# A change to a kernel

A Trainium2 kernel in raw Bass. Each change is traced through the code before it is run; then its result is given, and at the end why.

## The inputs

From the reference program:

~~~python
kernel_name = 'mk_gnn_resnorm_d4_gnn_r64_a70ec1'
~~~

The reference program's inputs, by name, type and shape:

~~~text
x: float32 [100000, 128]
src: int32 [25000]
dst: int32 [25000]
edge_type_3: int32 [25000]
L0_gnn_W: float32 [128, 128]
L0_gnn_b: float32 [128]
L1_gnn_W1: float32 [128, 128]
L1_gnn_b1: float32 [128]
L1_gnn_W2: float32 [128, 128]
L1_gnn_b2: float32 [128]
L2_gnn_W: float32 [128, 128]
L2_gnn_b: float32 [128]
L2_gnn_gamma: float32 [128]
L2_gnn_beta: float32 [128]
L3_gnn_relation_weights: float32 [3, 128, 128]
L3_gnn_lin_w: float32 [128, 128]
L3_gnn_lin_b: float32 [128]
L3_gnn_ln_gamma: float32 [128]
L3_gnn_ln_beta: float32 [128]
~~~

## The kernel

This version passes the check below. Parts that the changes do not touch are left out, as marked.

~~~python
import numpy as np
import concourse.bass as bass
from concourse import mybir
from concourse.alu_op_type import AluOpType as ALU
from contextlib import ExitStack
F32 = mybir.dt.float32
F16 = mybir.dt.float16
I32 = mybir.dt.int32
ACT = mybir.ActivationFunctionType
P = 128
N = 100000
D = 128
E = 25000
R = 3
G = 8
B = P * G
NB = -(-N // B)
NP = NB * B
LASTP = (N - (NB - 1) * B) // G
ED = G * D
# ... lines 21 to 33 stand in the diff
        def sb(name, shape, dt=F32):
            return ctx.enter_context(nc.sbuf_tensor(name, shape, dt))
        def sem(name):
            return ctx.enter_context(nc.semaphore(name))
        X = nc.dram_tensor("node_state", (NP, D), F32, kind="Internal").ap()
        Z = nc.dram_tensor("edge_sums", (NP + TRASH, D), F32, kind="Internal").ap()
        def batches(a, n):
            return a[0:n * B, :].rearrange("(b p g) f -> b p (g f)", p=P, g=G)
        Xb, Zb = batches(X, NB), batches(Z, NB)
        x_full, out_full = batches(x, NB - 1), batches(out, NB - 1)
        x_last = x[(NB - 1) * B:N, :].rearrange("(p g) f -> p (g f)", g=G)
        out_last = out[(NB - 1) * B:N, :].rearrange("(p g) f -> p (g f)", g=G)
        big = sb("big", [P, T * D])
# ... lines 47 to 61 stand in the diff
        b0B, b2B, blB, g4B, e4B = (sb(f"row_{n}", [P, D]) for n in ("b0", "b2", "bl", "gam4", "bet4"))
        b1C, b3C, g3C, e3C = (sb(f"col_{n}", [P, 1]) for n in ("b1", "b3", "gam3", "bet3"))
        bnA, bnB = sb("bn_scale", [P, 1]), sb("bn_shift", [P, 1])
        bna, bnb = sb("bn_scale_leaky", [P, 1]), sb("bn_shift_leaky", [P, 1])
        ident = sb("ident", [P, P])
        eps = sb("eps", [P, 1])
        raw = sb("edges_raw", [P, 3, T], I32)
        key = sb("edges_key", [P, 2, T])
        eidx = sb("edges_index", [P, 2, T], I32)
        row = sb("edges_row", [P, 2, T])
# ... lines 72 to 85 stand in the diff
        ohc = sb("onehot_col", [P, U, 2 * HC], F16)
        cS, cD = sb("rsqrt_deg_src", [P, 2 * HC]), sb("rsqrt_deg_dst", [P, 2 * HC])
        dg3, rd3 = sb("deg_in", [P, 2 * HC]), sb("recip_deg_in", [P, 2 * HC])
        norms = [dict(six=sb(f"bn_six_{i}", [P, U, G, 6]),
                      **{n: sb(f"{n}_{i}", [P, U, G]) for n in ("mean2", "diff", "var", "sd", "rs", "mean", "shift")})
                 for i in range(2)]
        bns = sb("bn_stats_all", [P, 2 * (NB - 1) + G, 6])
        bnm = sb("bn_mean_var", [P, 2])
        bnt = sb("bn_tmp", [P, 4])
        ps = ctx.enter_context(nc.psum_tensor("ps", [P, 8, 512], F32))
        def pair(i):
# ... lines 97 to 102 stand in the diff
            return table[:, bass.ds(b * G, G)].unsqueeze(2).to_broadcast([P, G, D])
        def per_feature(r):
            return r[:, :].unsqueeze(1).to_broadcast([P, G, D])
        def known(v):
            return isinstance(v, int)
# ... lines 108 to 136 stand in the diff
        N_CONST = 16 + 6
        pool_consts = sem("pool_consts")
        pchain = sem("pool_chain")
        keys_raw = sem("keys_raw")
        keys_padded = sem("keys_padded")
        prep = sem("vector_prep_chain")
        onehot = sem("onehot")
        hist_used = sem("hist_used")
        deg1 = sem("deg_plus_one")
        deg_sqrt = sem("deg_sqrt")
        wT_ps, wT_sb = sem("weights_T_psum"), sem("weights_T_sbuf")
        lat_chain, lat_table = sem("later_chain"), sem("later_table")
        prep_done = sem("prep_done")
        zeros_in = sem("trash_zeroed")
        deg_ready = sem("degrees_ready")
        targets = sem("scatter_indices_ready")
# ... lines 153 to 165 stand in the diff
            return dict(zl=zl, xl=xl, zs=zs, xs=xs, **{n: sem(f"{name}_{n}") for n in names.split()})
        p0 = node_pass("p0", "x_T xT_in proj biased z_out", xl=0, zs=0)
        p1 = node_pass("p1", "v ua dva var sd dvb x_out x_T xT_in proj z_out", zl=0, xl=1, zs=1, xs=0)
        p2 = node_pass("p2", "v x_T xT_in proj z_out", zl=1, zs=2)
# ... lines 170 to 173 left out
        p6 = node_pass("p6", "v xb dva var sd fin1 y gam ua var2 sd2 fin2 o_out", zl=5, xl=4, xs=3)
        fin_chain = [sem(f"fin_chain_{i}") for i in range(3)]
        bn_chain, bn_sd, bn_ready = sem("bn_chain"), sem("bn_sd"), sem("bn_ready")
        block = ctx.enter_context(nc.Block())
# ... lines 178 to 184 stand in the diff
        def after_p2(e):
            all_through(e, z_stored, p2["zs"])
        def after_p3(e):
            all_through(e, z_stored, p3["zs"])
            all_through(e, x_stored, p3["xs"])
        def after_p5(e):
            all_through(e, z_stored, p5["zs"])
            all_through(e, x_stored, p5["xs"])
        @block.sync
        def _(sp):
            for a, s in ((W0n, W0), (Wln, Wl), (W1s, W1), (W2s, W2), (W3s, W3)):
                sp.dma_start(a[:, :], s[:, :]).then_inc(consts_in, 16)
            sp.dma_start(Wrs[:, :].rearrange("i (r o) -> i r o", r=R),
                         Wr.rearrange("r i o -> i r o")).then_inc(consts_in, 16)
            for a, s in ((b0B, b0), (b2B, b2), (blB, bl), (g4B, gam4), (e4B, bet4)):
                sp.dma_start(a[:, :], s.unsqueeze(0).to_broadcast([P, D])).then_inc(consts_in, 16)
            for a, s in ((b1C, b1), (b3C, b3), (g3C, gam3), (e3C, bet3)):
                sp.dma_start(a[:, :], s.rearrange("(p o) -> p o", o=1)).then_inc(consts_in, 16)
            sp.wait_ge(raw_zero, 1)
# ... lines 204 to 210 stand in the diff
                    sp.dma_start(xin[0:LASTP, s, :], x_last).then_inc(xin_in[s], 16)
                else:
                    sp.dma_start(xin[:, s, :], (x_full if from_input else Xb)[b]).then_inc(xin_in[s], 16)
            def load_z(b, s, free):
                wait(sp, free, b - U + 1)
                sp.dma_start(zin[:, s, :], Zb[b]).then_inc(zin_in[s], 16)
            def load_steps(body):
                steps(sp, NB, 1, lambda t, s, live: body(t - 1, (s - 1) % U) if live(t - 1) else None)
            sp.wait_ge(prep_done, 1)
# ... lines 220 to 234 left out
            sp.wait_ge(bn_ready, 1)
# ... lines 236 to 248 left out
            sp.wait_ge(zeros_in, 16)
            all_through(sp, x_stored, p6["xs"])
        @block.gpsimd
        def _(pool):
            n = [0]
            def link(ins):
                n[0] += 1
                ins.then_inc(pchain, 1)
                pool.wait_ge(pchain, n[0])
# ... lines 258 to 267 stand in the diff
                last = nc.gpsimd.affine_select(out=key[:, i, :], in_=key[:, i, :], compare_op=ALU.is_ge,
                                               fill=float(N), base=E - 1, pattern=[[-1, T]], channel_multiplier=-T)
            last.then_inc(keys_padded, 1)
            def gather(layer, table, rows):
# ... lines 272 to 299 stand in the diff
                nc.gpsimd.tensor_tensor(g3(vv[:, s, :]), g3(zin[:, s, :]), per_node(table, b),
                                        ALU.mult).then_inc(q["v"], 1)
            def scale_out(q, b, s, table):
                pool.wait_ge(q["biased"], b + 1)
                nc.gpsimd.tensor_tensor(g3(zo[:, s, :]), g3(zo[:, s, :]), per_node(table, b),
                                        ALU.mult).then_inc(q["z_out"], 1)
            after_p0(pool)
            gather(0, 1, Z[:, :])
# ... lines 308 to 316 left out
            def p3_body(t, s, live):
                pool.wait_ge(zin_in[s], nth(p3["zl"], t, s))
                wait(pool, p3["x_out"], t - U + 1)
                nc.gpsimd.tensor_tensor(g3(vv[:, s, :]), g3(zin[:, s, :]), per_node(cD, t),
                                        ALU.mult).then_inc(p3["v_chain"], 1)
                pool.wait_ge(p3["v_chain"], t + 1)
                nc.gpsimd.tensor_tensor(g3(vv[:, s, :]), g3(vv[:, s, :]), per_feature(b2B),
                                        ALU.add).then_inc(p3["v"], 1)
# ... lines 325 to 329 left out
            def p5_body(t, s, live):
                if live(t - 12):
                    scale_out(p5, t - 12, s, dg3)
                if live(t - 3):
                    b, q = t - 3, (s - 3) % U
                    pool.wait_ge(p5["hT"], b + 1)
                    nc.gpsimd.tensor_tensor(hl[:, q, :], hl[:, q, :], vv[:, q, :], ALU.subtract).then_inc(p5["leaky"], 1)
# ... lines 337 to 342 left out
            def p6_body(t, s, live):
                if live(t - 4):
                    b, q = t - 4, (s - 4) % U
                    pool.wait_ge(p6["y"], b + 1)
                    nc.gpsimd.tensor_tensor(g3(zo[:, q, :]), g3(zo[:, q, :]), per_feature(g4B),
                                            ALU.mult).then_inc(p6["gam"], 1)
                if live(t - 4):
                    b, q = t - 4, (s - 4) % U
                    pool.wait_ge(xin_in[q], nth(p6["xl"], b, q))
                    nc.gpsimd.tensor_tensor(g3(xin[:, q, :]), g3(xin[:, q, :]), per_feature(e4B),
                                            ALU.add).then_inc(p6["xb"], 1)
# ... lines 354 to 357 left out
        def _(act):
            act.wait_ge(wT_ps, 1)
            nc.scalar.activation(W0s[:, :], ps[:, 6, 0:D], ACT.Copy)
            nc.scalar.activation(Wls[:, :], ps[:, 6, D:2 * D], ACT.Copy).then_inc(wT_sb, 1)
            act.wait_ge(deg1, 1)
            nc.scalar.activation(cS[:, :], cS[:, :], ACT.Sqrt).then_inc(deg_sqrt, 1)
            def evac(q, b, s, func, bias):
                act.wait_ge(q["x_T"], b + 1)
                wait(act, q["proj"], b - U + 1)
                if bias is None:
                    bank = 2 if q is p5 else s % 2
                    nc.scalar.activation(xT[:, s, :], pair_flat(bank), func).then_inc(q["xT_in"], 1)
                else:
                    nc.scalar.activation(xT[:, s, :], pair_flat(s % 2), func, bias=bias).then_inc(q["xT_in"], 1)
            def root(q, b, s, norm, var_sem, sd_sem, free):
                act.wait_ge(var_sem, b + 1)
                wait(act, free, b - U + 1)
                nc.scalar.activation(norm["sd"][:, s, :], norm["var"][:, s, :], ACT.Sqrt, bias=eps[:, 0:1],
                                     scale=1.0 / D).then_inc(sd_sem, 1)
            def project_out(q, b, s, table):
                act.wait_ge(q["proj"], b + 1)
                freed(act, z_stored, q["zs"], b, s)
                for g in range(G):
                    last = nc.scalar.activation(zo[:, s, g * D:(g + 1) * D], pair(2 + s % 2)[:, g, :], ACT.Copy,
                                                scale=table[:, bass.ds(b * G + g, 1)])
                last.then_inc(q["z_out"], 1)
            def store_z(q, b, s):
                act.wait_ge(q["z_out"], b + 1)
                act.dma_start(Zb[b], zo[:, s, :]).then_inc(z_stored[s], 16)
            def store_x(q, b, s):
                act.wait_ge(q["x_out"], b + 1)
# ... lines 389 to 424 stand in the diff
                if live(t):
                    evac(p0, t, s, ACT.Copy, None)
            act.wait_ge(prep_done, 1)
            steps(act, NB, 3, p0_body)
# ... lines 429 to 432 left out
            def mid(q, table):
                def body(t, s, live):
                    if live(t):
                        root(q, t, s, norms[0], q["var"], q["sd"], q["x_out"])
                    if live(t - 2):
                        evac(q, t - 2, (s - 2) % U, ACT.Copy, None)
                        store_x(q, t - 2, (s - 2) % U)
                    if live(t - 4):
                        project_out(q, t - 4, (s - 4) % U, table)
                        store_z(q, t - 4, (s - 4) % U)
# ... lines 443 to 464 left out
            def p5_body(t, s, live):
                if live(t - 9):
                    evac(p5, t - 9, (s - 9) % U, ACT.Copy, None)
                if live(t - 2):
                    b, q = t - 2, (s - 2) % U
                    act.wait_ge(p5["v_T"], b + 1)
                    wait(act, p5["h_back"], b - U + 1)
                    nc.scalar.activation(hl[:, q, :], pair_flat(0), ACT.Relu, bias=bnB[:, 0:1], scale=bnA[:, 0:1])
                    nc.scalar.activation(vv[:, q, :], pair_flat(0), ACT.Relu, bias=bnb[:, 0:1],
                                         scale=bna[:, 0:1]).then_inc(p5["hT"], 1)
# ... lines 475 to 484 left out
            def normalise(dst_, src_, norm, s):
                for g in range(G):
                    last = nc.scalar.activation(dst_[:, s, g * D:(g + 1) * D], src_[:, s, g * D:(g + 1) * D],
                                                ACT.Identity, bias=norm["shift"][:, s, g:g + 1],
                                                scale=norm["rs"][:, s, g:g + 1])
                return last
            def p6_body(t, s, live):
                if live(t - 3):
                    b, q = t - 3, (s - 3) % U
                    act.wait_ge(p6["fin1"], b + 1)
                    wait(act, p6["ua"], b - U + 1)
                    normalise(zo, vv, norms[0], q).then_inc(p6["y"], 1)
                if live(t - 8):
# ... lines 498 to 502 left out
                    if known(b) and b == NB - 1:
                        act.dma_start(out_last, xo[0:LASTP, q, :]).then_inc(x_stored[q], 16)
# ... lines 505 to 510 left out
            steps(act, NB, 8, p6_body)
        @block.vector
        def _(dve):
            n = [0]
            def link(ins):
                n[0] += 1
                ins.then_inc(prep, 1)
                dve.wait_ge(prep, n[0])
# ... lines 519 to 524 stand in the diff
            for r in range(R):
                nc.vector.tensor_scalar(typm[:, r, :], raw[:, 2, :], float(r), None, ALU.is_equal)
            dve.wait_ge(pool_consts, 1)
            nc.vector.tensor_copy(trash[:, :], trash_i[:, :])
            nc.vector.tensor_copy(ch[:, :], ci[:, :])
            dve.wait_ge(keys_padded, 1)
            link(nc.vector.tensor_copy(eidx[:, :, :], key[:, :, :]))
            nc.vector.tensor_scalar(tmpi[:, 0, :, :], eidx[:, :, :], 3, P - 1, ALU.logical_shift_right,
# ... lines 533 to 541 left out
            def one_hots(i):
                def body(t, s, live):
                    wait(dve, hist_used, i * T + t - U + 1)
                    nc.vector.tensor_scalar(ohp[:, s, :], ch[:, 0:P], row[:, i, bass.ds(t, 1)], None, ALU.is_equal)
                    nc.vector.tensor_scalar(ohc[:, s, :], ch[:, :], col[:, i, bass.ds(t, 1)], None,
                                            ALU.is_equal).then_inc(onehot, 1)
                steps(dve, T, 0, body)
                dve.wait_ge(hist_used, (i + 1) * T)
# ... lines 550 to 554 left out
            nc.vector.tensor_scalar(halves(cS), hist(0), 1.0, None, ALU.add).then_inc(deg1, 1)
            dve.wait_ge(deg_sqrt, 1)
            nc.vector.reciprocal(cS[:, :], cS[:, :]).then_inc(prep_done, 1)
            def dst_degrees():
                one_hots(1)
                nc.vector.tensor_scalar(halves(cD), hist(1), 1.0, None, ALU.add).then_inc(deg1, 1)
# ... lines 561 to 564 left out
            def scatter_indices(i):
                dve.wait_ge(lat_table, (i + 1) * NG)
                link(nc.vector.tensor_scalar(later[:, i, :], later[:, i, :], 1.0, None, ALU.min))
                link(nc.vector.tensor_tensor(tgt[:, :], trash[:, :], key[:, i, :], ALU.subtract))
                link(nc.vector.tensor_tensor(tgt[:, :], tgt[:, :], later[:, i, :], ALU.mult))
                link(nc.vector.tensor_tensor(tgt[:, :], tgt[:, :], key[:, i, :], ALU.add))
# ... lines 571 to 619 stand in the diff
                    last = nc.vector.bn_stats(six[:, s, g, :], a[:, g, :])
                last.then_inc(chain, 1)
                dve.wait_ge(chain, b * 3 + 1)
                nc.vector.tensor_tensor(diff[:, s, :], six[:, s, :, 1], six[:, s, :, 4], ALU.subtract)
                nc.vector.tensor_tensor(mean2[:, s, :], six[:, s, :, 1], six[:, s, :, 4], ALU.add)
                nc.vector.tensor_tensor(var[:, s, :], six[:, s, :, 2], six[:, s, :, 5], ALU.add).then_inc(chain, 1)
                dve.wait_ge(chain, b * 3 + 2)
                nc.vector.tensor_tensor(diff[:, s, :], diff[:, s, :], diff[:, s, :], ALU.mult)
                nc.vector.tensor_scalar(norm["mean"][:, s, :], mean2[:, s, :], 0.5, None, ALU.mult).then_inc(chain, 1)
                dve.wait_ge(chain, b * 3 + 3)
                nc.vector.scalar_tensor_tensor(out=var[:, s, :], in0=diff[:, s, :], scalar=D / 4.0, in1=var[:, s, :],
                                               op0=ALU.mult, op1=ALU.add).then_inc(done, 1)
            def norm_out(q, b, s, a=vv):
# ... lines 633 to 635 left out
                wait(dve, q["x_T"], b - U + 1)
                freed(dve, x_stored, q["xs"], b, s)
                dve.wait_ge(q["dvb"], b + 1)
                for g in range(G):
                    last = nc.vector.tensor_scalar(xo[:, s, g * D:(g + 1) * D], a[:, s, g * D:(g + 1) * D],
                                                   norm["mean"][:, s, g:g + 1], norm["rs"][:, s, g:g + 1],
                                                   ALU.subtract, ALU.mult)
                last.then_inc(q["x_out"], 1)
            def biased(q, b, s, bias, bank):
                dve.wait_ge(q["proj"], b + 1)
                freed(dve, z_stored, q["zs"], b, s)
                nc.vector.tensor_tensor(g3(zo[:, s, :]), pair(bank), per_feature(bias), ALU.add).then_inc(q["biased"], 1)
            def p0_body(t, s, live):
                biased(p0, t, s, b0B, 2 + s % 2)
                dve.wait_ge(p0["biased"], t + 1)
                nc.vector.tensor_tensor(g3(zo[:, s, :]), g3(zo[:, s, :]), per_node(cS, t), ALU.mult).then_inc(p0["z_out"], 1)
# ... lines 652 to 657 left out
            def p1_body(t, s, live):
                if live(t):
                    dve.wait_ge(p1["v"], t + 1)
                    dve.wait_ge(xin_in[s], nth(p1["xl"], t, s))
                    nc.vector.scalar_tensor_tensor(out=vv[:, s, :], in0=vv[:, s, :], scalar=0.0, in1=xin[:, s, :],
                                                   op0=ALU.max, op1=ALU.add).then_inc(p1["ua"], 1)
# ... lines 664 to 694 left out
            def p4_body(t, s, live):
                dve.wait_ge(p4["x_T"], t + 1)
                if known(t) and t == NB - 1:
                    for g in range(G):
                        last = nc.vector.bn_stats(bns[:, 2 * (NB - 1) + g, :], pair(s)[:, g, 0:LASTP])
                else:
                    for h in range(2):
                        last = nc.vector.bn_stats(bns[:, bass.ds(t * 2 + h, 1), :].rearrange("p a e -> p (a e)"),
# ... lines 703 to 746 left out
            def p6_body(t, s, live):
# ... lines 748 to 755 left out
                if live(t - 1):
                    b, q = t - 1, (s - 1) % U
                    dve.wait_ge(p6["v"], b + 1)
                    wait(dve, p6["fin1"], b - U + 1)
                    ln_stats(g3(vv[:, q, :]), b, q, norms[0], p6["dva"], p6["var"])
                if live(t - 5):
# ... lines 762 to 764 left out
                    wait(dve, p6["o_out"], b - U + 1)
                    nc.vector.tensor_tensor(xT[:, q, :], zo[:, q, :], xin[:, q, :], ALU.add).then_inc(p6["ua"], 1)
# ... lines 767 to 770 left out
        def _(pe):
# ... lines 772 to 774 left out
            nc.tensor.transpose(ps[:, 6, D:2 * D], Wln[:, :], ident[:, :]).then_inc(wT_ps, 1)
            def histogram(i):
                def count(t, s, first, final):
                    pe.wait_ge(onehot, i * T + t + 1)
                    for h in range(2):
                        last = nc.tensor.matmul(ps[:, 4 + 2 * i + h, 0:HC], ohp[:, s, :],
                                                ohc[:, s, h * HC:(h + 1) * HC], start=first, stop=final)
                    last.then_inc(hist_used, 1)
# ... lines 783 to 790 left out
            def key_rows(s, bank, done):
                for k in range(K):
                    last = nc.tensor.transpose(ps[:, bank, k * P:(k + 1) * P],
                                               kslot[:, s, k:k + 1].to_broadcast([P, P]), ident[:, :])
                last.then_inc(done, 1)
            pe.wait_ge(prep_done, 1)
            def transpose_batch(a, bank, done):
                for g in range(G):
                    last = nc.tensor.transpose(pair(bank)[:, g, :], a[:, g * D:(g + 1) * D], ident[:, :])
                last.then_inc(done, 1)
            def project(q, b, s, weight, bank, free, lag):
                pe.wait_ge(q["xT_in"], b + 1)
                wait(pe, free, b - lag + 1)
                for g in range(G):
                    last = nc.tensor.matmul(pair(bank)[:, g, :], xT[:, s, g * D:(g + 1) * D], weight[:, :],
                                            start=True, stop=True)
# ... lines 807 to 854 stand in the diff
                        a(t, s)
                        wait(pe, q["xT_in"], t - 2 + 1)
                        transpose_batch(ring(q)[:, s, :], s % 2, q["x_T"])
                    if live(t - 2):
                        project(q, t - 2, (s - 2) % U, weight, 2 + s % 2, free, 2)
                steps(pe, NB, 2, body)
            def ring(q):
                return xin if q is p0 else vv if q is p2 else xo
            plain(p0, lambda t, s: pe.wait_ge(xin_in[s], nth(p0["xl"], t, s)), W0s, p0["biased"])
# ... lines 864 to 879 left out
            def p4_body(t, s, live):
                pe.wait_ge(p4["v"], t + 1)
                wait(pe, p4["stats"], t - U + 1)
# ... lines 883 to 885 left out
            def p5_body(t, s, live):
                if live(t - 8):
                    pe.wait_ge(p5["x_out"], t - 8 + 1)
                    wait(pe, p5["xT_in"], t - 8)
# ... lines 890 to 892 left out
                if live(t - 4):
                    pe.wait_ge(p5["leaky"], t - 4 + 1)
                    wait(pe, p5["ua"], t - 4)
                    transpose_batch(hl[:, s, :], 1, p5["h_back"])
                if live(t - 1):
                    b, q = t - 1, (s - 1) % U
                    pe.wait_ge(p5["v"], b + 1)
                    wait(pe, p5["hT"], b)
# ... lines 901 to 922 left out
~~~

## The check

Each version is built for the chip and then run in the instruction-level simulator with its race detector on. The run must end, and the outputs must be finite and agree with the reference within bounds. A version can fail by a data race, a semaphore race, a deadlock, NaN or inf, wrong values, a read of memory that it has not written, or a refusal by the build. The simulator fills memory that was never written with NaN and refuses most reads of bytes that still belong to an earlier tile. The race detector takes semaphore waits and drains, with what follows from them, as order. Queue order serves between TensorE's matmuls and transposes, except in the row-tile case below; on another engine it does not order a compute instruction's write after an earlier compute instruction's read, whatever the distance. It also counts as data races, when nothing orders them, two engines on one PSUM bank and 32-partition quadrant, reads included; two matmuls from different row tiles of one tiling mode into one bank and quadrant; and two Pool instructions in which different Q7 cores both read or both write the same 16 partitions, the cores being counted from each operand's start partition. A wait on an engine's compute instruction covers its earlier compute instructions. Most reads of SBUF or PSUM bytes last written under another tensor's name are refused, padding included.

## Change 1, to the kernel above

~~~diff
--- before.py
+++ after.py
@@ -21,13 +21,16 @@
 T = -(-E // P)
 EFULL = E // T
 EREST = E - EFULL * T
-K = 4
+K = 2
 NG = T // K
-TRASH = K * P
+TT = 2 * K
+TRASH = TT * P
 HC = NB * G // 2
 U = 4
+UE = 8
+M = 4
 EPS = 1e-5
-assert T % K == 0 and LASTP * G + (NB - 1) * B == N and (T - EREST) > 0
+assert T % TT == 0 and LASTP * G + (NB - 1) * B == N and (T - EREST) > 0
 def build(nc, x, src, dst, edge_type, W0, b0, W1, b1, W2, b2, W3, b3, gam3, bet3, Wr, Wl, bl, gam4, bet4, out):
     ctx = ExitStack()
     with ctx:
@@ -47,15 +50,17 @@
         zin, xin, vv, xo, xT, zo = (big[:, i * U * ED:(i + 1) * U * ED].rearrange("p (s e) -> p s e", s=U)
                                     for i in range(6))
         messages = big[:, :].rearrange("p (g e) -> p g e", e=K * D)
-        gat = sb("gathered_rows", [P, U, K * D])
-        gatT = sb("gathered_rows_T", [P, 2, K * D])
-        relmsg = sb("relation_messages", [P, 2, K * D])
-        same = sb("same_target", [P, 2, K, K * P])
+        gat = sb("gathered_rows", [P, UE, K * D])
+        gatT = sb("gathered_rows_T", [P, M, K * D])
+        relmsg = sb("relation_messages", [P, M, K * D])
+        matrices = sb("same_target", [P, 2 * M * K * K * P])
+        same, carry = (matrices[:, i * M * K * K * P:(i + 1) * M * K * K * P].rearrange(
+            "p (a k e) -> p a k e", a=M, k=K) for i in range(2))
         sca = gat
-        hl = same[:, :, :, :].rearrange("p a k e -> p (a k e)").rearrange("p (s e) -> p s e", s=U)
-        gidx = sb("gather_index_slot", [P, U, K], I32)
-        sidx = sb("scatter_index_slot", [P, U, K], I32)
-        kslot = sb("key_slot", [P, U, K])
+        hl = matrices[:, :].rearrange("p (s e) -> p s e", s=U)
+        gidx = sb("gather_index_slot", [P, UE, K], I32)
+        sidx = sb("scatter_index_slot", [P, UE, K], I32)
+        kslot = sb("key_slot", [P, UE, K])
         W0n, Wln = sb("W0_natural", [P, D]), sb("Wl_natural", [P, D])
         W0s, W1s, W2s, W3s, Wls = (sb(f"weight_{n}", [P, D]) for n in ("0", "1", "2", "3", "l"))
         Wrs = sb("weight_relations", [P, R * D])
@@ -72,14 +77,16 @@
         col = sb("edges_col", [P, 2, T])
         tmpi = sb("tmp_int", [P, 2, 2, T], I32)
         later = sb("later_same_target", [P, 2, T])
-        latg = sb("later_slot", [P, U, 2, K])
+        final = sb("last_of_group", [P, 2, T])
+        latg = sb("later_slot", [P, M, 2, K])
+        latn = sb("later_next_slot", [P, M, K])
         sidxt = sb("scatter_index", [P, 2, T], I32)
         trash_i = sb("trash_int", [P, T], I32)
         trash = sb("trash", [P, T])
         tgt = sb("target", [P, T])
         typm = sb("type_mask", [P, R, T])
-        after = sb("after_mask", [P, P])
-        scr = sb("scratch", [P, K * P])
+        after_mask = sb("after_mask", [P, P])
+        scr = sb("scratch", [P, TT * P])
         ci = sb("column_int", [P, 2 * HC], I32)
         ch = sb("column_half", [P, 2 * HC], F16)
         ohp = sb("onehot_row", [P, U, P], F16)
@@ -97,6 +104,8 @@
             return ps[:, 2 * i:2 * i + 2, :].rearrange("p a (h f) -> p (a h) f", f=D)
         def pair_flat(i):
             return ps[:, 2 * i:2 * i + 2, :].rearrange("p a e -> p (a e)")
+        def sums_of(layer, q):
+            return ps[:, 2 if layer == 4 else 2 + q % 2, 0:K * D]
         def g3(a):
             return a.rearrange("p (g f) -> p g f", g=G)
         def per_node(table, b):
@@ -108,29 +117,36 @@
         def wait(eng, s, v):
             if not known(v) or v > 0:
                 eng.wait_ge(s, v)
-        def steps(eng, n, skew, body):
-            head = min(n, U * -(-(skew + U) // U))
-            rounds = (n - head) // U
+        def steps(eng, n, skew, body, slots=U):
+            head = min(n, slots * -(-(skew + slots) // slots))
+            rounds = (n - head) // slots
             for t in range(head):
-                body(t, t % U, lambda b: 0 <= b < n)
+                body(t, t % slots, lambda b: 0 <= b < n)
             if rounds:
                 with eng.Fori(0, rounds) as i:
-                    for u in range(U):
-                        body(i * U + (head + u), u, lambda b: True)
-            for t in range(head + rounds * U, n + skew):
-                body(t, t % U, lambda b: 0 <= b < n)
-        def nth(j, b, s, n=NB, unit=16):
-            return j * -(-(n - s) // U) * unit + (b - s) * (unit // U) + unit
-        def all_through(eng, ring, j, n=NB, unit=16):
-            for s in range(U):
-                eng.wait_ge(ring[s], (j + 1) * -(-(n - s) // U) * unit)
-        def freed(eng, ring, j, b, s, n=NB, unit=16):
-            if not known(b) or b >= U:
-                eng.wait_ge(ring[s], nth(j, b - U, s, n, unit))
+                    for u in range(slots):
+                        body(i * slots + (head + u), u, lambda b: True)
+            for t in range(head + rounds * slots, n + skew):
+                body(t, t % slots, lambda b: 0 <= b < n)
+        def nth(j, b, s, n=NB, unit=16, slots=U):
+            return j * -(-(n - s) // slots) * unit + (b - s) * (unit // slots) + unit
+        def all_through(eng, ring, j, n=NB, unit=16, slots=U):
+            for s in range(slots):
+                eng.wait_ge(ring[s], (j + 1) * -(-(n - s) // slots) * unit)
+        def freed(eng, ring, j, b, s, n=NB, unit=16, slots=U):
+            if not known(b) or b >= slots:
+                eng.wait_ge(ring[s], nth(j, b - slots, s, n, unit, slots))
         def group(layer, b, s):
-            return nth(layer, b, s, NG, 16 * K)
-        def sems(name):
-            return [sem(f"{name}_{s}") for s in range(U)]
+            return nth(layer, b, s, NG, 16 * K, UE)
+        def group_freed(eng, ring, layer, b, s):
+            freed(eng, ring, layer, b, s, NG, 16 * K, UE)
+        def all_groups(eng, ring, layer):
+            all_through(eng, ring, layer, NG, 16 * K, UE)
+        def at(layer):
+            return dict(targets=1, matrices=2, sums=4) if layer < 4 else dict(
+                gT=3, gT_in=4, targets=5, relations=5, matrices=6, first_type=6, other_types=7, sums=8)
+        def sems(name, slots=U):
+            return [sem(f"{name}_{s}") for s in range(slots)]
         zin_in, xin_in, z_stored, x_stored = sems("zin_in"), sems("xin_in"), sems("z_stored"), sems("x_stored")
         raw_zero = sem("raw_zero")
         consts_in = sem("consts_in")
@@ -153,13 +169,13 @@
         key_slot = sem("key_slot_in")
         begun = sem("indirect_group_begun")
         gidx_in = sem("gather_index_in")
-        gathered = sems("gathered")
+        gathered = sems("gathered", UE)
         keyR = sem("keyR")
         same_in = sem("same_in")
         grouped = sem("grouped")
         msg_in = sem("message_in")
         sca_in = sem("scatter_rows_in")
-        scattered = sem("scattered")
+        scattered = sems("scattered", UE)
         gatT_ps, gatT_sb, rel_ps, rel_in, rel_chain = (sem(n) for n in (
             "gatheredT_psum", "gatheredT_sbuf", "relations_psum", "relation_msg_in", "relation_chain"))
         def node_pass(name, names, zl=0, xl=0, zs=0, xs=0):
@@ -178,7 +194,7 @@
         def after_p0(e):
             all_through(e, z_stored, p0["zs"])
         def after_edges(e, layer):
-            e.wait_ge(scattered, 16 * T * (layer + 1))
+            all_groups(e, scattered, layer)
         def after_p1(e):
             all_through(e, z_stored, p1["zs"])
             all_through(e, x_stored, p1["xs"])
@@ -204,7 +220,7 @@
             for i, s in enumerate((src, dst, edge_type)):
                 sp.dma_start(raw[0:EFULL, i, :], s[0:EFULL * T].rearrange("(p t) -> p t", t=T)).then_inc(consts_in, 16)
                 sp.dma_start(raw[EFULL:EFULL + 1, i, 0:EREST], s[EFULL * T:E].unsqueeze(0)).then_inc(consts_in, 16)
-            sp.dma_start(Z[NP:NP + TRASH, :].rearrange("(p k) f -> p (k f)", k=K), scr[:, :]).then_inc(zeros_in, 16)
+            sp.dma_start(Z[NP:NP + TRASH, :].rearrange("(p k) f -> p (k f)", k=TT), scr[:, :]).then_inc(zeros_in, 16)
             def load_x(b, s, free, from_input):
                 wait(sp, free, b - U + 1)
                 if from_input and known(b) and b == NB - 1:
@@ -258,10 +274,10 @@
             link(nc.gpsimd.memset(ident[:, :], 0.0))
             link(nc.gpsimd.affine_select(out=ident[:, :], in_=ident[:, :], compare_op=ALU.not_equal, fill=1.0, base=0,
                                          pattern=[[-1, P]], channel_multiplier=1))
-            link(nc.gpsimd.memset(after[:, :], 1.0))
-            link(nc.gpsimd.affine_select(out=after[:, :], in_=after[:, :], compare_op=ALU.is_gt, fill=0.0,
+            link(nc.gpsimd.memset(after_mask[:, :], 1.0))
+            link(nc.gpsimd.affine_select(out=after_mask[:, :], in_=after_mask[:, :], compare_op=ALU.is_gt, fill=0.0,
                                          base=0, pattern=[[1, P]], channel_multiplier=-1))
-            nc.gpsimd.iota(trash_i[:, :], pattern=[[0, NG], [P, K]], base=NP, channel_multiplier=1)
+            nc.gpsimd.iota(trash_i[:, :], pattern=[[0, T // TT], [P, TT]], base=NP, channel_multiplier=1)
             nc.gpsimd.iota(ci[:, :], pattern=[[1, 2 * HC]], base=0, channel_multiplier=0).then_inc(pool_consts, 1)
             pool.wait_ge(keys_raw, 1)
             for i in range(2):
@@ -272,28 +288,33 @@
                 def body(t, s, live):
                     base = layer * NG
                     wait(pool, gidx_in, base + t + 1)
-                    wait(pool, grouped, base + t - U + 1)
+                    if layer < 4:
+                        wait(pool, grouped, base + t - UE + 1)
+                    else:
+                        wait(pool, gatT_ps, t - UE + 1)
                     pool.sem_inc(begun, 1)
                     for k in range(K):
                         nc.gpsimd.indirect_dma_start(
                             out=gat[:, s, k * D:(k + 1) * D], out_offset=None, in_=rows,
                             in_offset=bass.IndirectOffsetOnAxis(ap=gidx[:, s, k:k + 1], axis=0)).then_inc(gathered[s], 16)
-                steps(pool, NG, 0, body)
+                steps(pool, NG, 0, body, UE)
             def scatter(layer):
-                all_through(pool, gathered, layer, NG, 16 * K)
+                all_groups(pool, gathered, layer)
                 if layer == 0:
                     pool.wait_ge(zeros_in, 16)
                 def body(t, s, live):
                     base = layer * NG
                     wait(pool, sca_in, base + t + 1)
-                    wait(pool, scattered, (base + t) * 16 * K)
+                    if not known(t) or t >= 2:
+                        q = (s - 2) % UE
+                        pool.wait_ge(scattered[q], group(layer, t - 2, q))
                     pool.sem_inc(begun, 1)
                     for k in range(K):
                         nc.gpsimd.indirect_dma_start(
                             out=Z[:, :], out_offset=bass.IndirectOffsetOnAxis(ap=sidx[:, s, k:k + 1], axis=0),
                             in_=sca[:, s, k * D:(k + 1) * D], in_offset=None,
-                            compute_op=ALU.add).then_inc(scattered, 16)
-                steps(pool, NG, 0, body)
+                            compute_op=ALU.add).then_inc(scattered[s], 16)
+                steps(pool, NG, 0, body, UE)
             def scale(q, b, s, table, free):
                 pool.wait_ge(zin_in[s], nth(q["zl"], b, s))
                 wait(pool, free, b - U + 1)
@@ -389,36 +410,37 @@
                 act.dma_start(Xb[b], xo[:, s, :]).then_inc(x_stored[s], 16)
             def edges(layer):
                 base = layer * NG
-                lag = 3 if layer == 4 else 2
+                after = at(layer)
                 def body(t, s, live):
-                    if live(t - lag):
-                        b, q = t - lag, (s - lag) % U
+                    if layer == 4 and live(t - after["gT_in"]):
+                        b, q = t - after["gT_in"], (s - after["gT_in"]) % UE
+                        act.wait_ge(gatT_ps, b + 1)
+                        wait(act, rel_ps, b - M + 1)
+                        nc.scalar.activation(gatT[:, q % M, :], ps[:, 3, 0:K * P], ACT.Copy).then_inc(gatT_sb, 1)
+                    if layer == 4 and live(t - after["first_type"]):
+                        b, q = t - after["first_type"], (s - after["first_type"]) % UE
+                        act.wait_ge(rel_ps, b + 1)
+                        wait(act, grouped, base + b - M + 1)
+                        for k in range(K):
+                            last = nc.scalar.activation(relmsg[:, q % M, k * D:(k + 1) * D],
+                                                        ps[:, 4 + q % 2 * K + k, 0:D], ACT.Copy,
+                                                        scale=typm[:, 0, bass.ds(b * K + k, 1)])
+                        last.then_inc(rel_in, 1)
+                    if live(t - after["sums"]):
+                        b, q = t - after["sums"], (s - after["sums"]) % UE
                         act.wait_ge(grouped, base + b + 1)
                         nc.scalar.activation(messages[:, bass.ds(b, 1), :].rearrange("p a e -> p (a e)"),
-                                             ps[:, 2 + q % 2 if layer < 4 else 2, :], ACT.Copy).then_inc(msg_in, 1)
-                    if layer == 4 and live(t - 2):
-                        b, q = t - 2, (s - 2) % U
-                        act.wait_ge(rel_ps, b + 1)
-                        wait(act, grouped, base + b - 2 + 1)
-                        for k in range(K):
-                            last = nc.scalar.activation(relmsg[:, q % 2, k * D:(k + 1) * D], ps[:, 4 + k, 0:D],
-                                                        ACT.Copy, scale=typm[:, 0, bass.ds(b * K + k, 1)])
-                        last.then_inc(rel_in, 1)
-                    if layer == 4 and live(t - 1):
-                        b, q = t - 1, (s - 1) % U
-                        act.wait_ge(gatT_ps, b + 1)
-                        wait(act, rel_ps, b - 2 + 1)
-                        nc.scalar.activation(gatT[:, q % 2, :], ps[:, 3, :], ACT.Copy).then_inc(gatT_sb, 1)
-                steps(act, NG, lag, body)
-                all_through(act, gathered, layer, NG, 16 * K)
+                                             sums_of(layer, q), ACT.Copy).then_inc(msg_in, 1)
+                steps(act, NG, after["sums"], body, UE)
+                all_groups(act, gathered, layer)
                 act.wait_ge(msg_in, base + NG)
                 act.wait_ge(targets, min(layer, 1) + 1)
                 def copies(t, s, live):
-                    wait(act, scattered, (base + t - U + 1) * 16 * K)
+                    group_freed(act, scattered, layer, t, s)
                     nc.scalar.activation(sidx[:, s, :], sidxt[:, min(layer, 1), bass.ds(t * K, K)], ACT.Copy)
                     nc.scalar.activation(sca[:, s, :], messages[:, bass.ds(t, 1), :].rearrange("p a e -> p (a e)"),
                                          ACT.Copy).then_inc(sca_in, 1)
-                steps(act, NG, 0, copies)
+                steps(act, NG, 0, copies, UE)
             def p0_body(t, s, live):
                 if live(t - 3):
                     store_z(p0, t - 3, (s - 3) % U)
@@ -519,6 +541,7 @@
             nc.vector.memset(raw[:, :, :], 0)
             nc.vector.memset(eps[:, :], EPS)
             nc.vector.memset(latg[:, :, :, :], 0.0)
+            nc.vector.memset(latn[:, :, :], 0.0)
             nc.vector.memset(scr[:, :], 0.0).then_inc(raw_zero, 1)
             dve.wait_ge(consts_in, 16 * (15 + 6))
             nc.vector.tensor_copy(key[:, :, :], raw[:, 0:2, :]).then_inc(keys_raw, 1)
@@ -571,49 +594,73 @@
                 nc.vector.tensor_copy(sidxt[:, i, :], tgt[:, :]).then_inc(targets, 1)
             def edges(layer, gi, ki):
                 base = layer * NG
+                after = at(layer)
                 def body(t, s, live):
-                    if live(t):
-                        freed(dve, gathered, layer, t, s, NG, 16 * K)
-                        nc.vector.tensor_copy(gidx[:, s, :], eidx[:, gi, bass.ds(t * K, K)]).then_inc(gidx_in, 1)
-                        wait(dve, keyR, base + t - U + 1)
-                        nc.vector.tensor_copy(kslot[:, s, :], key[:, ki, bass.ds(t * K, K)]).then_inc(key_slot, 1)
-                    if live(t - 1):
-                        b, q = t - 1, (s - 1) % U
-                        dve.wait_ge(keyR, base + b + 1)
-                        wait(dve, grouped, base + b - 2 + 1)
-                        for k in range(K):
-                            mine = key[:, ki, bass.ds(b * K + k, 1)]
-                            if layer > 1:
-                                last = nc.vector.tensor_scalar(same[:, q % 2, k, k * P:], ps[:, q % 2, k * P:],
-                                                               mine, None, ALU.is_equal)
-                                continue
-                            nc.vector.scalar_tensor_tensor(
-                                out=scr[:, k * P:(k + 1) * P], in0=ps[:, q % 2, k * P:(k + 1) * P], scalar=mine, in1=after[:, :],
-                                op0=ALU.is_equal, op1=ALU.mult, accum_out=latg[:, q, 0, k:k + 1])
-                            last = nc.vector.tensor_scalar(same[:, q % 2, k, k * P:(k + 1) * P],
-                                                           ps[:, q % 2, k * P:(k + 1) * P], mine, None, ALU.is_equal)
-                            if k < K - 1:
-                                last = nc.vector.tensor_scalar(
-                                    same[:, q % 2, k, (k + 1) * P:], ps[:, q % 2, (k + 1) * P:], mine, 0.0,
-                                    ALU.is_equal, ALU.add, accum_out=latg[:, q, 1, k:k + 1])
-                        last.then_inc(same_in, 1)
-                        if layer <= 1:
-                            dve.wait_ge(same_in, base + b + 1)
-                            nc.vector.tensor_tensor(later[:, ki, bass.ds(b * K, K)], latg[:, q, 0, :],
-                                                    latg[:, q, 1, :], ALU.add).then_inc(lat_table, 1)
-                    if layer == 4 and live(t - 2):
-                        b, q = t - 2, (s - 2) % U
+                    if layer == 4 and live(t - after["other_types"]):
+                        b, q = t - after["other_types"], (s - after["other_types"]) % UE
                         dve.wait_ge(rel_in, b + 1)
                         for r in range(1, R):
                             if r > 1:
                                 dve.wait_ge(rel_chain, b * (R - 1) + (r - 1))
                             for k in range(K):
-                                m = relmsg[:, q % 2, k * D:(k + 1) * D]
+                                m = relmsg[:, q % M, k * D:(k + 1) * D]
                                 last = nc.vector.scalar_tensor_tensor(
-                                    out=m, in0=ps[:, 4 + k, r * D:(r + 1) * D],
+                                    out=m, in0=ps[:, 4 + q % 2 * K + k, r * D:(r + 1) * D],
                                     scalar=typm[:, r, bass.ds(b * K + k, 1)], in1=m, op0=ALU.mult, op1=ALU.add)
                             last.then_inc(rel_chain, 1)
-                steps(dve, NG, 2 if layer == 4 else 1, body)
+                    if live(t):
+                        group_freed(dve, gathered, layer, t, s)
+                        nc.vector.tensor_copy(gidx[:, s, :], eidx[:, gi, bass.ds(t * K, K)]).then_inc(gidx_in, 1)
+                        wait(dve, keyR, base + t - UE + 1)
+                        nc.vector.tensor_copy(kslot[:, s, :], key[:, ki, bass.ds(t * K, K)]).then_inc(key_slot, 1)
+                    if live(t - after["matrices"]):
+                        b, q = t - after["matrices"], (s - after["matrices"]) % UE
+                        first = known(b) and b == 0
+                        m = q % M
+                        dve.wait_ge(keyR, base + b + 1)
+                        wait(dve, grouped, base + b - M + 1)
+                        for k in range(K):
+                            mine = key[:, ki, bass.ds(b * K + k, 1)]
+                            if layer > 1:
+                                last = nc.vector.tensor_scalar(same[:, m, k, k * P:], ps[:, q % 2, k * P:K * P],
+                                                               mine, None, ALU.is_equal)
+                                continue
+                            nc.vector.scalar_tensor_tensor(
+                                out=scr[:, k * P:(k + 1) * P], in0=ps[:, q % 2, k * P:(k + 1) * P], scalar=mine,
+                                in1=after_mask[:, :], op0=ALU.is_equal, op1=ALU.mult, accum_out=latg[:, m, 0, k:k + 1])
+                            last = nc.vector.tensor_scalar(same[:, m, k, k * P:(k + 1) * P],
+                                                           ps[:, q % 2, k * P:(k + 1) * P], mine, None, ALU.is_equal)
+                            if k < K - 1:
+                                last = nc.vector.tensor_scalar(
+                                    same[:, m, k, (k + 1) * P:], ps[:, q % 2, (k + 1) * P:K * P], mine, 0.0,
+                                    ALU.is_equal, ALU.add, accum_out=latg[:, m, 1, k:k + 1])
+                        if not first:
+                            if layer <= 1:
+                                dve.wait_ge(lat_table, base + b)
+                            for k in range(K):
+                                its = key[:, ki, bass.ds((b - 1) * K + k, 1)]
+                                flag = final[:, ki, bass.ds((b - 1) * K + k, 1)]
+                                if layer > 1:
+                                    last = nc.vector.tensor_scalar(carry[:, m, k, :], ps[:, q % 2, 0:K * P], its,
+                                                                   flag, ALU.is_equal, ALU.mult)
+                                else:
+                                    last = nc.vector.scalar_tensor_tensor(
+                                        out=carry[:, m, k, :], in0=ps[:, q % 2, 0:K * P], scalar=its,
+                                        in1=flag.to_broadcast([P, K * P]), op0=ALU.is_equal, op1=ALU.mult,
+                                        accum_out=latn[:, m, k:k + 1])
+                        last.then_inc(same_in, 1)
+                        if layer <= 1:
+                            dve.wait_ge(same_in, base + b + 1)
+                            nc.vector.tensor_tensor(later[:, ki, bass.ds(b * K, K)], latg[:, m, 0, :],
+                                                    latg[:, m, 1, :], ALU.add).then_inc(lat_chain, 1)
+                            dve.wait_ge(lat_chain, base + b + 1)
+                            last = nc.vector.tensor_scalar(final[:, ki, bass.ds(b * K, K)],
+                                                           later[:, ki, bass.ds(b * K, K)], 0.0, None, ALU.is_equal)
+                            if not first:
+                                before = later[:, ki, bass.ds((b - 1) * K, K)]
+                                last = nc.vector.tensor_tensor(before, before, latn[:, m, :], ALU.add)
+                            last.then_inc(lat_table, 1)
+                steps(dve, NG, max(after["matrices"], after["sums"] - 1 if layer == 4 else 0), body, UE)
             def ln_stats(a, b, s, norm, chain, done):
                 six, mean2, diff, var = norm["six"], norm["mean2"], norm["diff"], norm["var"]
                 for g in range(G):
@@ -807,48 +854,53 @@
                 last.then_inc(q["proj"], 1)
             def edges(layer, ki):
                 base = layer * NG
-                lag = 3 if layer == 4 else 2
+                after = at(layer)
                 def body(t, s, live):
-                    if live(t - lag):
-                        b, q = t - lag, (s - lag) % U
+                    if live(t - after["sums"]):
+                        b, q = t - after["sums"], (s - after["sums"]) % UE
                         if layer == 4:
                             pe.wait_ge(rel_chain, (b + 1) * (R - 1))
-                            rows, bank = relmsg[:, q % 2, :], 2
-                            wait(pe, msg_in, base + b)
+                            rows = relmsg[:, q % M, :]
                         else:
                             pe.wait_ge(gathered[q], group(layer, b, q))
-                            rows, bank = gat[:, q, :], 2 + q % 2
-                            wait(pe, msg_in, base + b - 2 + 1)
+                            rows = gat[:, q, :]
                         pe.wait_ge(same_in, base + b + 1)
+                        wait(pe, msg_in, base + b)
+                        first = known(b) and b == 0
                         for j in range(K):
+                            to = sums_of(layer, q)[:, j * D:(j + 1) * D]
                             for k in range(j + 1):
-                                last = nc.tensor.matmul(ps[:, bank, j * D:(j + 1) * D],
-                                                        same[:, q % 2, k, j * P:(j + 1) * P],
-                                                        rows[:, k * D:(k + 1) * D], start=k == 0, stop=k == j)
+                                last = nc.tensor.matmul(to, same[:, q % M, k, j * P:(j + 1) * P],
+                                                        rows[:, k * D:(k + 1) * D], start=k == 0, stop=first and k == j)
+                            for k in range(0 if first else K):
+                                last = nc.tensor.matmul(to, carry[:, q % M, k, j * P:(j + 1) * P],
+                                                        big[:, bass.ds(((b - 1) * K + k) * D, D)],
+                                                        start=False, stop=k == K - 1)
                         last.then_inc(grouped, 1)
-                    if layer == 4 and live(t - 2):
-                        b, q = t - 2, (s - 2) % U
+                    if live(t - after["targets"]):
+                        b, q = t - after["targets"], (s - after["targets"]) % UE
+                        wait(pe, same_in, base + b - 2 + 1)
+                        if layer <= 1:
+                            wait(pe, lat_table, base + b - 2 + 1)
+                        pe.wait_ge(key_slot, base + b + 1)
+                        key_rows(q, q % 2, keyR)
+                    if layer == 4 and live(t - after["relations"]):
+                        b, q = t - after["relations"], (s - after["relations"]) % UE
                         pe.wait_ge(gatT_sb, b + 1)
-                        wait(pe, rel_chain, b * (R - 1))
+                        wait(pe, rel_chain, (b - 1) * (R - 1))
                         for k in range(K):
-                            last = nc.tensor.matmul(ps[:, 4 + k, 0:R * D], gatT[:, q % 2, k * P:(k + 1) * P],
+                            last = nc.tensor.matmul(ps[:, 4 + q % 2 * K + k, 0:R * D], gatT[:, q % M, k * P:(k + 1) * P],
                                                     Wrs[:, :], start=True, stop=True)
                         last.then_inc(rel_ps, 1)
-                    if layer == 4 and live(t - 1):
-                        b, q = t - 1, (s - 1) % U
+                    if layer == 4 and live(t - after["gT"]):
+                        b, q = t - after["gT"], (s - after["gT"]) % UE
                         pe.wait_ge(gathered[q], group(layer, b, q))
                         wait(pe, gatT_sb, b)
                         for k in range(K):
                             last = nc.tensor.transpose(ps[:, 3, k * P:(k + 1) * P], gat[:, q, k * D:(k + 1) * D],
                                                        ident[:, :])
                         last.then_inc(gatT_ps, 1)
-                    if live(t):
-                        wait(pe, same_in, base + t - 2 + 1)
-                        if layer <= 1:
-                            wait(pe, lat_table, base + t - 2 + 1)
-                        pe.wait_ge(key_slot, base + t + 1)
-                        key_rows(s, s % 2, keyR)
-                steps(pe, NG, lag, body)
+                steps(pe, NG, after["sums"], body, UE)
             def plain(q, a, weight, free):
                 def body(t, s, live):
                     if live(t):
~~~

### Trace

1. Hunks in order.
- Constants: K 4→2, TT=4, TRASH=TT*P, UE=8, M=4.
- Buffers: `gat`, `gatT` and `relmsg` reshaped; `matrices` holds `same` and `carry`, with `hl` over it; index slots become 8 deep.
- `final` and `latn` added, `latg` M deep, `after` renamed `after_mask`, `scr` sized by TT.
- `sums_of`: banks 2/3, or 2 in layer 4. `steps`, `nth`, `all_through` and `freed` gain `slots`; `group`, `group_freed`, `all_groups` and `at` are defined.
- `gathered` and `scattered` are 8-deep rings; `after_edges` follows.
- Trash DMA and iota use TT.
- Pool: layer 4 gather waits `gatT_ps`; scatter waits group t-2.
- ACT: new lags, groups modulo M, `group_freed` in `copies`.
- DVE: `latn` memset, new lags, carry matrices, `final`, `lat_chain`.
- PE: carry matmuls, `msg_in` wait, relation banks `4 + q % 2 * K + k`.

2. Shapes. T=196, NG=98, 196 % 4 = 0. Each of `same` and `carry` is M*K*K*P = 2048 floats, giving a=4, k=2, e=256. `hl` is 4096 floats = 4 x 1024, as a scaled [P, ED] slot needs. `messages` is 98 x 256 = 25088, exactly T*D.

3. Space. gat 8192 B, gatT 4096, relmsg 4096 and matrices 16384 equal the old sizes. Growth is `final` at 1568 B and a few words. The printed buffers add to about 198100 B against about 212992 usable (208 KiB, the Trainium skill's SBUF page). It fits. Eleven more semaphores bring a rough count near 140 of the 256 on the core, of which some are reserved.

4. Ring counts. unit = 32, slots = 8, so each b-s step of 8 adds 32. Slots 0 and 1 have ceil(98/8)=ceil(97/8)=13 groups, the others 12; `nth` and `all_through` agree. `steps`: skew 2, 4, 7 or 8 gives head 16; rounds = 82//8 = 10; the tail starts at 96. Head is a multiple of 8, so q = b % 8, and q % M and q % 2 are b % 4 and b % 2.

5. Does the carry give the right sums? Row j of group b gets equal-key rows of blocks k<=j, plus `carry` times `big[:, ds(((b-1)*K+k)*D, D)]`, which is messages[b-1] block k. `flag` is `final`, true only for the last row of its key in b-1, so each chain sum enters once. The source row then gains `latn` > 0 in `later` and goes to trash. The last group of a consecutive chain scatters the whole sum. A key absent from b+1 but present in b+2 is scattered twice, and group b+2 waits for b. Padding rows (key N) follow the same rule.

6. Scatter overlap. Groups t-1 and t may be in flight together. Keys they share are diverted out of t-1. Trash rows are NP + P*(t % 4) + p: group b uses columns 2b and 2b+1, so neighbours use different rows. t=2: q=0, value layer*416+32, which both DMAs of group 0 must finish; the next increment on that semaphore belongs to group 8, not yet issued. Accumulates onto one row are therefore ordered.

7. PSUM flags. For b>0, j=0: start at same k=0, then two carry matmuls with start=False, stop on the last. j=1 start clears the bank's bits, but the j=0 columns are complete and keep their data. b=0 stops at k==j. Sound.

8. PE operands. `dve.wait_ge(grouped ... b - M + 1)` guards both `same` and `carry` slot b%4. Across layers, b=0 waits only base-3, yet slot 0 was last used by group 96. Does that race? `dve.wait_ge(keyR, base + b + 1)` waits on a PE instruction issued after every earlier sum, and a wait covers earlier ones. It also covers PE's reads of `hl`. Messages b-1 are covered by `wait(pe, msg_in, base + b)`. That wait also frees bank 2 or 3 before rewriting.

9. Key rows. Banks 0/1: PE waits same_in(b-2), whose increment is on the last DVE reader, now the carry op. NG is even, so the cross-layer wait base-1 hits group 96, same parity. `kslot`: DVE has already observed every keyR of the prior layer. `gidx` at t<8 of a new layer has no printed wait; the intervening DVE lines are left out, so nothing can be shown against it.

10. DVE chain, layers 0 and 1. Group 1: waits lat_table>=1, which covers `final` of group 0; carry ops write `latn`; same_in wait; later(1) with lat_chain=2 waited; final(1); then later(0) += latn, lat_table=2. Is later(0) rewritten while final(0) still reads it? No: lat_table>=1 followed final(0). For a middle group, lat_table also covers final(b-1), which precedes the incrementing op. `latg` reuse at b+4 follows lat_chain; `latn` reuse follows lat_table; `scr` reuse follows same_in. `latg[...,1,1]` stays at its memset zero. `latn` is never read for b=0. Layer 1 continues at 98+b. Other use of lat_chain, if any, is in left-out lines.

11. Legality. The layer>1 carry `tensor_scalar` has one PSUM input and two fp32 pointer scalars. The `scalar_tensor_tensor` has one PSUM input and an SBUF broadcast. Outputs are in SBUF. The matmul reads SBUF on both sides. All start at partition 0.

12. Deadlock, layers<4. DVE step t needs keyR(t-2), from PE step t-1, which first does sums(t-5) needing same_in(t-5), DVE step t-3, and message t-6, ACT step t-2. No cycle.

13. Deadlock, layer 4. DVE other_types(t-7) needs rel_in from ACT step t-1; that needs rel_ps(t-7) from PE step t-2; that needs gatT_sb(t-7) from ACT step t-3 and rel_chain through t-9 from DVE step t-2. PE sums(t-10) there needs rel_chain(t-10), DVE step t-3. kslot(t) needs keyR(t-8), PE step t-3. All point backward. DVE skew max(6,7)=7 covers the last other_types.

14. Layer 4 memory. Relations banks 4,5 / 6,7 alternate; `wait(pe, rel_chain, (b - 1) * (R - 1))` at b=2 is 2, so both DVE passes over group 0 ended. ACT reads a bank before rel_in, DVE after. gatT slot b%4 is guarded by rel_ps(b-4), relmsg by grouped(b-4), bank 3 by gatT_sb, gat by gatT_ps(t-8).

15. `copies`: for t<8 of a later layer no scattered wait remains. Is sidx still being read? `all_groups(act, gathered, layer)` follows the pass stores, which follow zin loads after `after_edges`, so the previous scatters are complete. For t>=8 `group_freed` closes it.

16. Weighing. No fault found. The riskiest new access is the PE read of `big` for messages b-1, closed by `wait(pe, msg_in, base + b)`; next the overlapped scatters, closed by `later` plus the t-2 wait. Residual risk lies in left-out lines and in the many register-held offsets. The forecast is a pass.

Verdict before the run: it passes the check (chance of passing: 81 in 100).

### Result

The version passed the check.

## Why change 1 passed

A near version failed with a data race:

~~~text
PsumBankConflict: PSUM bank conflict (core 0): PE WRITE(ps) and the earlier Activation READ(ps) both use PSUM bank 3, partitions 0-31, and nothing orders them: the earlier instruction is Activation instruction #4514 and engine PE is only synchronized with Activation instructions through #4508.
Prior Instruction I-6581 : ACT Activation wait:S[gatheredT_psum]>=1 out=[dt.float32@gathered_rows_T_set:[[1024, 128], [1, 256]]] in=[dt.float32@ps_set+1536:[[4096, 128], [1, 256]], 0, 1, 0] func=ActivationFunctionType.Copy  update:S[gatheredT_sbuf]++1
[cut]
~~~

From that version to this one:

~~~diff
--- before.py
+++ after.py
@@ -105,8 +105,6 @@
         def pair_flat(i):
             return ps[:, 2 * i:2 * i + 2, :].rearrange("p a e -> p (a e)")
-        def half(bank, q):
-            return ps[:, bank, q % 2 * K * D:(q % 2 + 1) * K * D]
         def sums_of(layer, q):
-            return half(2, q) if layer == 4 else ps[:, 2 + q % 2, 0:K * D]
+            return ps[:, 2 if layer == 4 else 2 + q % 2, 0:K * D]
         def g3(a):
             return a.rearrange("p (g f) -> p g f", g=G)
@@ -419,5 +417,5 @@
                         act.wait_ge(gatT_ps, b + 1)
                         wait(act, rel_ps, b - M + 1)
-                        nc.scalar.activation(gatT[:, q % M, :], half(3, q), ACT.Copy).then_inc(gatT_sb, 1)
+                        nc.scalar.activation(gatT[:, q % M, :], ps[:, 3, 0:K * P], ACT.Copy).then_inc(gatT_sb, 1)
                     if layer == 4 and live(t - after["first_type"]):
                         b, q = t - after["first_type"], (s - after["first_type"]) % UE
@@ -880,12 +878,4 @@
                                                         start=False, stop=k == K - 1)
                         last.then_inc(grouped, 1)
-                    if layer == 4 and live(t - after["gT"]):
-                        b, q = t - after["gT"], (s - after["gT"]) % UE
-                        pe.wait_ge(gathered[q], group(layer, b, q))
-                        wait(pe, gatT_sb, b - 2 + 1)
-                        for k in range(K):
-                            last = nc.tensor.transpose(half(3, q)[:, k * P:(k + 1) * P], gat[:, q, k * D:(k + 1) * D],
-                                                       ident[:, :])
-                        last.then_inc(gatT_ps, 1)
                     if live(t - after["targets"]):
                         b, q = t - after["targets"], (s - after["targets"]) % UE
@@ -903,4 +893,12 @@
                                                     Wrs[:, :], start=True, stop=True)
                         last.then_inc(rel_ps, 1)
+                    if layer == 4 and live(t - after["gT"]):
+                        b, q = t - after["gT"], (s - after["gT"]) % UE
+                        pe.wait_ge(gathered[q], group(layer, b, q))
+                        wait(pe, gatT_sb, b)
+                        for k in range(K):
+                            last = nc.tensor.transpose(ps[:, 3, k * P:(k + 1) * P], gat[:, q, k * D:(k + 1) * D],
+                                                       ident[:, :])
+                        last.then_inc(gatT_ps, 1)
                 steps(pe, NG, after["sums"], body, UE)
             def plain(q, a, weight, free):
~~~

In layer 4 the easiest place to break is bank 3, where PE transposes group b and Activation copies it out to `gatT`. With K=2 a group fills 256 of the bank's 512 columns, so two groups could share it by halves.

The near version did that: `half(3, q)` with `wait(pe, gatT_sb, b - 2 + 1)`. For b=1 the value is 0, so `wait` issues nothing. PE may write the second half of bank 3 while Activation reads the first.

The message shows that read: it waits `gatheredT_psum` >= 1, starts at `ps_set+1536` (3*512, the first half) and takes 256 columns, which is group 0. PE was synchronized with Activation only through #4508, and the read is #4514. The writer is likely group 1's transpose; the message names only PE.

The rule is in the message and the PSUM page: two engines on one bank and quadrant conflict even at disjoint columns.

Here `wait(pe, gatT_sb, b)` makes PE await every copy through group b-1. At b=1 it needs 1, the increment on group 0's read. Bank 2 is safe by `wait(pe, msg_in, base + b)`. The key banks 0/1 and relation banks 4,5 / 6,7 alternate whole banks.

The trace in hindsight. The forecast was right. Step 14 decided it, with the clause "bank 3 by gatT_sb", though it never worked out the wait's value or tested the conflict by whole bank. Steps 7 and 8 closed bank 2, and step 9 closed banks 0 and 1. Recounted and correct: 98 groups, rings of 13 and 12, ten rounds, 416+32, and the step offsets in 12 and 13. Step 9 (`gidx` at t<8), step 10 (other uses of `lat_chain`) and step 15 (order across passes) rested on left-out lines. The pass settles these for the simulator only; the chip was not run.

To carry over. When a change makes PSUM tiles smaller than a bank, check each cross-engine wait per bank and quadrant rather than per column range: a wait that allows two groups in flight in the same quadrants needs two banks, not two halves of one.
